# A change to a kernel

A Trainium2 kernel in raw Bass. Each change is traced through the code before it is run; then its result is given, and at the end why.

## The reference

~~~python
import numpy as np
import jax
import jax.numpy as jnp
def _softmax(x, axis=-1):
    return jax.nn.softmax(x, axis=axis)
def _gelu(x):
    return jax.nn.gelu(x, approximate=True)
def _silu(x):
    return jax.nn.silu(x)
def _sigmoid(x):
    return jax.nn.sigmoid(x)
def _layernorm(x, axis=-1, eps=1e-05):
    m = jnp.mean(x, axis=axis, keepdims=True)
    v = jnp.var(x, axis=axis, keepdims=True)
    return (x - m) / jnp.sqrt(v + eps)
def _scatter_add(tgt, idx, src, axis=0):
    return tgt.at[idx].add(src)
def _segment_sum(src, seg, n):
    return jax.ops.segment_sum(src, seg, n)
kernel_name = 'mk_xattn_ffn_d1_seqx_r8_4145a1'
def setup_inputs(seed: int=0):
    np.random.seed(seed)
    _w = jnp.asarray
    def _rec_inputs():
        import jax
        import jax.numpy as jnp
        _rk = jax.random.key(seed)
        x = 0.5 + 0.2887 * jax.random.normal(jax.random.fold_in(_rk, 1), (4, 256, 256), jnp.float32)
        _lenS = 256 - jax.random.randint(jax.random.fold_in(_rk, 7), (4,), 0, max(1, 256 // 4) + 1, jnp.int32)
        _lenS2 = 256 - jax.random.randint(jax.random.fold_in(_rk, 8), (4,), 0, max(1, 256 // 4) + 1, jnp.int32)
        _ctx_512P = jax.random.normal(jax.random.fold_in(_rk, 11), (4, 16, 64), jnp.float32)
        _ctx_512c = jax.random.dirichlet(jax.random.fold_in(_rk, 511), 0.3 * jnp.ones((16,), jnp.float32), (4, 256))
        _ctx_512t = jnp.einsum('bsk,bkd->bsd', _ctx_512c, _ctx_512P)
        _ctx_512t = _ctx_512t * jax.lax.rsqrt(jnp.mean(jnp.square(_ctx_512t)) + 1e-12) * 0.953939
        ctx_512 = -0.000392918 + 0.999932 * (_ctx_512t + 0.3 * jax.random.normal(jax.random.fold_in(_rk, 611), (4, 256, 64), jnp.float32))
        return (x, ctx_512)
    x, ctx_512 = _rec_inputs()
    def _L0_xattn_setup():
        import jax, jax.numpy as jnp
        import numpy as np
        B, N, D = (16, 256, 64)
        H = 4
        TOP_K_RATIO = 0.3
        key = jax.random.key(seed)
        k1, k2, k3, k4 = jax.random.split(key, 4)
        h = jax.random.normal(k1, (B, N, D), dtype=jnp.float32)
        adj_raw = jax.random.uniform(k2, (B, N, N), dtype=jnp.float32)
        lim = 1.0 / np.sqrt(D)
        Wq = jax.random.uniform(k3, (D, D), minval=-lim, maxval=lim, dtype=jnp.float32)
        Wk = jax.random.uniform(k4, (D, D), minval=-lim, maxval=lim, dtype=jnp.float32)
        gamma_raw = jnp.float32(-0.85)
        return {'h': h, 'adj_raw': adj_raw, 'Wq': Wq, 'Wk': Wk, 'gamma_raw': gamma_raw}
    _L0_xattn_all = _L0_xattn_setup()
    _L0_xattn_in = {k: v for k, v in _L0_xattn_all.items() if k in ('Wq', 'Wk', 'gamma_raw')}
    del _L0_xattn_all
    def _L0_ffn_setup():
        import jax, jax.numpy as jnp
        import numpy as np
        B, S, H = (1, 64, 256)
        I = 192
        E = 32
        K = 4
        SCALE = 1.8
        key = jax.random.key(seed)
        ks = jax.random.split(key, 9)
        init = lambda k, shape: jax.random.normal(k, shape, jnp.float32) * (1.0 / np.sqrt(shape[-1]))
        return {'x': jax.random.normal(ks[0], (B, S, H), jnp.float32), 'router_w': init(ks[1], (E, H)), 'router_b': jnp.zeros((E,), jnp.float32), 'gate_w': init(ks[2], (E, I, H)), 'up_w': init(ks[3], (E, I, H)), 'down_w': init(ks[4], (E, H, I)), 'shared_gate_w': init(ks[5], (I, H)), 'shared_up_w': init(ks[6], (I, H)), 'shared_down_w': init(ks[7], (H, I))}
    _L0_ffn_all = _L0_ffn_setup()
    _L0_ffn_in = {k: v for k, v in _L0_ffn_all.items() if k in ('router_w', 'router_b', 'gate_w', 'up_w', 'down_w', 'shared_gate_w', 'shared_up_w', 'shared_down_w')}
    del _L0_ffn_all
    return {'x': x, 'ctx_512': ctx_512, 'L0_xattn_Wq': _L0_xattn_in['Wq'], 'L0_xattn_Wk': _L0_xattn_in['Wk'], 'L0_xattn_gamma_raw': _L0_xattn_in['gamma_raw'], 'L0_ffn_router_w': _L0_ffn_in['router_w'], 'L0_ffn_router_b': _L0_ffn_in['router_b'], 'L0_ffn_gate_w': _L0_ffn_in['gate_w'], 'L0_ffn_up_w': _L0_ffn_in['up_w'], 'L0_ffn_down_w': _L0_ffn_in['down_w'], 'L0_ffn_shared_gate_w': _L0_ffn_in['shared_gate_w'], 'L0_ffn_shared_up_w': _L0_ffn_in['shared_up_w'], 'L0_ffn_shared_down_w': _L0_ffn_in['shared_down_w']}
def reference(x, ctx_512, L0_xattn_Wq, L0_xattn_Wk, L0_xattn_gamma_raw, L0_ffn_router_w, L0_ffn_router_b, L0_ffn_gate_w, L0_ffn_up_w, L0_ffn_down_w, L0_ffn_shared_gate_w, L0_ffn_shared_up_w, L0_ffn_shared_down_w):
    import jax
    import jax.numpy as jnp
    def _L0_xattn_ref(h, adj_raw, Wq, Wk, gamma_raw):
        import jax, jax.numpy as jnp
        import numpy as np
        B, N, D = (16, 256, 64)
        H = 4
        TOP_K_RATIO = 0.3
        b, n, dm = h.shape
        d = dm // H
        Q = (h @ Wq.T).reshape(b, n, H, d).transpose(0, 2, 1, 3)
        K = (h @ Wk.T).reshape(b, n, H, d).transpose(0, 2, 1, 3)
        sim = jnp.einsum('bhnd,bhmd->bnm', Q, K) / (jnp.sqrt(jnp.float32(d)) * H)
        k = max(1, int(n * TOP_K_RATIO))
        topk_vals = jax.lax.top_k(sim, k)[0]
        threshold = topk_vals[:, :, -1:]
        sparse_mask = (sim >= threshold).astype(sim.dtype)
        A_learned = jax.nn.sigmoid(sim) * sparse_mask
        A_learned = (A_learned + jnp.swapaxes(A_learned, -1, -2)) * 0.5
        gamma = jax.nn.sigmoid(gamma_raw)
        return (1.0 - gamma) * adj_raw + gamma * A_learned
    def _L0_ffn_ref(x, router_w, router_b, gate_w, up_w, down_w, shared_gate_w, shared_up_w, shared_down_w):
        import jax, jax.numpy as jnp
        import numpy as np
        B, S, H = (1, 64, 256)
        I = 192
        E = 32
        K = 4
        SCALE = 1.8
        b, s, h = x.shape
        xf = x.reshape(-1, h).astype(jnp.float32)
        logits = xf @ router_w.T + router_b
        top_vals, top_idx = jax.lax.top_k(logits, K)
        rw = jax.nn.softmax(top_vals, axis=-1) * SCALE
        combine = jnp.einsum('tke,tk->te', jax.nn.one_hot(top_idx, E, dtype=xf.dtype), rw)
        g = jax.nn.silu(jnp.einsum('th,eih->tei', xf, gate_w))
        u = jnp.einsum('th,eih->tei', xf, up_w)
        routed = jnp.einsum('tei,ehi,te->th', g * u, down_w, combine)
        sg = jax.nn.silu(xf @ shared_gate_w.T)
        su = xf @ shared_up_w.T
        shared = sg * su @ shared_down_w.T
        return (routed + shared).reshape(b, s, h)
    x = x + _L0_xattn_ref(ctx_512, _layernorm(x, axis=-1), L0_xattn_Wq, L0_xattn_Wk, L0_xattn_gamma_raw)
    x = x + _L0_ffn_ref(_layernorm(x, axis=-1), L0_ffn_router_w, L0_ffn_router_b, L0_ffn_gate_w, L0_ffn_up_w, L0_ffn_down_w, L0_ffn_shared_gate_w, L0_ffn_shared_up_w, L0_ffn_shared_down_w)
    return x
_drawn_inputs = setup_inputs
def setup_inputs(seed=0):
    import zlib
    import numpy as np
    out = dict(_drawn_inputs(seed))
    spreads = {'L0_ffn_router_b': (0.0, 0.1)}
    factors = {}
    for name, (base, spread) in spreads.items():
        noise = np.random.default_rng([zlib.crc32(name.encode()), seed]).standard_normal(out[name].shape)
        drawn = base * np.exp(spread * noise) if base else spread * noise
        out[name] = jnp.asarray(drawn.astype(out[name].dtype))
    for name, factor in factors.items():
        out[name] = (out[name] * factor).astype(out[name].dtype)
    return out
~~~

## The kernel

This version passes the check below. Parts that the changes do not touch are left out, as marked.

~~~python
import concourse.bass as bass
from concourse import mybir
from contextlib import ExitStack
P = 128
NB, N, H, DC = 4, 256, 256, 64
TOK = NB * N
NJ = TOK // P
E, I, TOPK = 32, 192, 4
KTH = int(N * 0.3)
EPS = 1e-5
ROUTE_SCALE = 1.8
SIM_SCALE = 1.0 / 16.0
KH = H // P
IC = I // 2
GU = 2 * I
XW = H + 2 * TOPK
MAX_TILES = E + (TOK * TOPK - E) // P
MIN_TILES = TOK * TOPK // P
UNROLL = 4
LEAD = 3
GROUPS = -(-(MAX_TILES - 2) // UNROLL)
EARLY = (NB - 1) * 2
NCOL = 72
assert NCOL >= MAX_TILES + 4 and NCOL % 4 == 0
ROWS = TOK + P
NEG = -3.0e38
OHG = 8
WGRP = 4
FINAL = (((0, 4), (4, 8)), ((0, 2), (2, 4), (4, 6), (6, 7), (7, 8)))
def build(nc, x, ctx_wqk, gamma, router_w, router_b, w_gu, w_down, ws_gu, ws_down, out):
    f32, f16 = mybir.dt.float32, mybir.dt.float16
    i32, u32 = mybir.dt.int32, mybir.dt.uint32
    ALU = mybir.AluOpType
    ACT = mybir.ActivationFunctionType
    AX = mybir.AxisListType.X
    rows_dram = nc.dram_tensor("token_rows", (ROWS, XW), f32, kind="Internal").ap()
    acc_dram = [nc.dram_tensor(f"acc{a}", (ROWS, H), f32, kind="Internal").ap() for a in range(2)]
    ctx = ExitStack()
    with ctx:
        def sb(name, shape, dt=f32):
            return ctx.enter_context(nc.sbuf_tensor(name, shape, dt))
        def sem(name):
            return ctx.enter_context(nc.semaphore(name))
# ... lines 44 to 49 left out
        x_sb = sb("x_sb", [P, NJ, H])
        xg_sb = x_sb[:, 0:5, :].rearrange("p j h -> p (j h)")[:, 0:4 * XW].rearrange("p (u w) -> p u w", u=4)
        arena = sb("arena", [P, 4736])
# ... lines 53 to 58 left out
        a_sb = arena[:, 4224:4736].rearrange("p (i n) -> p i n", i=2)
# ... lines 60 to 72 left out
        xn_of = [xn_sb, y_sb]
        gu_cp = sb("gu_cp", [P, 2, GU])
        zero_sb = gu_cp[:, 1, 0:XW]
        ident = sb("ident", [P, P])
# ... lines 77 to 85 left out
        pidx = sb("pidx", [P, 1])
        gam = sb("gam", [P, 4])
        st1 = sb("st1", [P, NJ, 6])
        mv1 = sb("mv1", [P, NJ, 2])
        r1 = sb("r1", [P, 6, NJ])
        half = sb("half", [P, 1])
        st2 = sb("st2", [P, 2, 6])
        mv2 = sb("mv2", [P, 2, 2])
        r2 = sb("r2", [P, 5, 2])
        m8 = sb("m8", [P, 2, 8])
        v8 = sb("v8", [P, NJ, 8])
        i8 = sb("i8", [P, NJ, 8], u32)
        iw_sb = sb("iw_sb", [P, NJ, 2 * TOPK])
        idx_f, rw = iw_sb[:, :, 0:TOPK], iw_sb[:, :, TOPK:]
        ex = sb("ex", [P, NJ, TOPK])
        sm = sb("sm", [P, 3, NJ])
        cnt_i = sb("cnt_i", [P, 2, E], i32)
        ntl = work_sb[:, 0, 0:4 * E].rearrange("p (n e) -> p n e", e=E)
        first_h = ntl[:, 2, 0:E // 2].bitcast(f16)
# ... lines 105 to 121 left out
        pk = [ctx.enter_context(nc.psum_tensor(f"pk{n}", [P, 512], f32)) for n in range(8)]
        xnt_ps = [pk[4], pk[0]]
        l_ctx, l_gam, l_rt, l_ws = sem("l_ctx"), sem("l_gam"), sem("l_rt"), sem("l_ws")
        l_x = [sem(f"l_x{hf}") for hf in range(2)]
        l_w = [sem(f"l_w{n}") for n in range(2 * E // WGRP)]
        c_pool, c_dve, c_ready = sem("c_pool"), sem("c_dve"), sem("c_ready")
        qk_mm, qk_ev = sem("qk_mm"), sem("qk_ev")
        sim_mm, sim_ev, sig_ev, sig_rdy, masked = sem("sim_mm"), sem("sim_ev"), sem("sig_ev"), sem("sig_rdy"), sem("masked")
        gam_rdy, st1_rdy, pre_rdy, pool_ch = sem("gam_rdy"), sem("st1_rdy"), sem("pre_rdy"), sem("pool_ch")
        chain_k = [sem(f"chain_k{i}") for i in range(5)]
        dve_ch = sem("dve_ch")
        at_mm, x1_rdy, st2_rdy, xn_rdy = sem("at_mm"), sem("x1_rdy"), sem("st2_rdy"), sem("xn_rdy")
        xnt_mm, xnt_ev, lg_mm, lg_ev = sem("xnt_mm"), sem("xnt_ev"), sem("lg_mm"), sem("lg_ev")
        sgu_mm, sgu_ev, sh_rdy, sht_mm, sht_ev = sem("sgu_mm"), sem("sgu_ev"), sem("sh_rdy"), sem("sht_mm"), sem("sht_ev")
        sy_mm, sy_ev, sacc, xa_rdy = sem("sy_mm"), sem("sy_ev"), sem("sacc"), sem("xa_rdy")
        d_rows = [[sem(f"d_rows{b}{i}") for i in range(2)] for b in range(2)]
        d_acc = [sem("d_acc"), sem("d_acc_last")]
        d_zero, d_choices = sem("d_zero"), sem("d_choices")
        v_rdy, ex_rdy, oh_rdy, rank_mm = sem("v_rdy"), sem("ex_rdy"), sem("oh_rdy"), sem("rank_mm")
        ed_rdy, et_mm, slots_rdy, rw_rdy, toh_rdy, tab_mm = (sem(n) for n in ("ed_rdy", "et_mm", "slots_rdy", "rw_rdy", "toh_rdy", "tab_mm"))
        tab_rdy, soh_rdy, tok_rdy = sem("tab_rdy"), sem("soh_rdy"), sem("tok_rdy")
        g_done = [sem(f"g_done{u}") for u in range(UNROLL)]
# ... lines 144 to 152 left out
        block = ctx.enter_context(nc.Block())
        @block.sync
        def _(sp):
            sp.dma_start(cw_sb, ctx_wqk).then_inc(l_ctx, 16)
            for hf in range(2):
                j0 = hf * NJ // 2
                sp.dma_start(x_sb[:, j0:j0 + NJ // 2, :], x[j0 * P:(j0 + NJ // 2) * P, :].rearrange("(j p) h -> p j h", p=P)).then_inc(l_x[hf], 16)
            sp.dma_start(gam[:, 0:1], gamma.to_broadcast([P, 1])).then_inc(l_gam, 16)
            sp.dma_start(rw_sb[:, :], router_w).then_inc(l_rt, 16)
# ... lines 162 to 168 left out
            def weights(n0, n1):
                for n in range(n0, n1):
                    e0 = n * WGRP
                    if n == E // WGRP - 1:
                        sp.wait_ge(masked, 2 * NB - 2)
                    sp.dma_start(wgu_sb[:, e0:e0 + WGRP, :], w_gu[:, e0:e0 + WGRP, :]).then_inc(l_w[2 * n], 16)
                    sp.dma_start(wd_sb[:, e0:e0 + WGRP, :], w_down[:, e0:e0 + WGRP, :]).then_inc(l_w[2 * n + 1], 16)
            def store_residual(b):
                for i in range(2):
                    n = 2 * b + i
                    sp.wait_ge(sacc, n + 1)
                    sp.dma_start(acc_dram[0][n * P:(n + 1) * P, :], x_sb[:, n, :]).then_inc(d_acc[b // (NB - 1)], 16)
            weight_groups = (2, 5, 7, 8, 8)
            weights(0, weight_groups[0])
            for b in range(NB):
                for i in range(2):
                    n = 2 * b + i
                    sp.wait_ge(xn_rdy, n + 1)
                    sp.dma_start(rows_dram[n * P:(n + 1) * P, 0:H], xn_of[b % 2][:, i, :]).then_inc(d_rows[b % 2][i], 16)
                weights(weight_groups[b], weight_groups[b + 1])
                if b:
# ... lines 190 to 196 left out
            def pieces(t, c0, c1):
                return t[c0 * P:c1 * P, :].rearrange("(j p) h -> p j h", p=P)
# ... lines 199 to 207 left out
        def _(pool):
            pool.memset(zero_sb, 0.0).then_inc(c_ready, 1)
            pool.memset(half[:, :], -0.5).then_inc(c_pool, 1)
            pool.memset(ident[:, :], 0.0).then_inc(c_pool, 1)
            pool.memset(ones_h[:, :], 1.0).then_inc(c_pool, 1)
            pool.memset(ones_f[:, :], 1.0).then_inc(c_pool, 1)
            pool.memset(zero_i[:, :], 0).then_inc(c_pool, 1)
            pool.iota(iota_i, [[1, P]], base=0, channel_multiplier=0).then_inc(c_pool, 1)
            pool.iota(pidx_i[:, :], [[P, NJ]], base=0, channel_multiplier=1).then_inc(c_pool, 1)
            pool.wait_ge(c_ready, 1)
            for a in range(2):
                pool.dma_start(acc_dram[a][TOK:ROWS, :], gu_cp[:, 1, 0:H]).then_inc(sc_done[a], 16)
            pool.wait_ge(c_pool, 7)
            pool.affine_select(out=ident[:, :], in_=ident[:, :], compare_op=ALU.not_equal, fill=1.0, base=0,
                               pattern=[[-1, P]], channel_multiplier=1).then_inc(c_pool, 1)
            pool.affine_select(out=before_h[:, :], in_=ones_h[:, :], compare_op=ALU.is_gt, fill=0.0, base=0,
                               pattern=[[1, P]], channel_multiplier=-1).then_inc(c_pool, 1)
            pool.tensor_copy(iota_f[:, :], iota_i).then_inc(c_pool, 1)
            pool.tensor_copy(iota_h[:, :], iota_i).then_inc(c_pool, 1)
            pool.tensor_copy(pidx[:, :], pidx_i[:, 0:1]).then_inc(c_pool, 1)
            pool.tensor_scalar(tok1[:, :], pidx_i[:, :], 1.0, None, ALU.add).then_inc(c_pool, 1)
            pool.tensor_scalar(pad_row[:, :], pidx_i[:, 0:1], float(TOK + 1), None, ALU.add).then_inc(c_pool, 1)
            pool.wait_ge(gam_rdy, 1)
            pool.tensor_scalar(gam[:, 2:3], gam[:, 1:2], -1.0, 1.0, ALU.mult, ALU.add).then_inc(c_pool, 1)
            pool.tensor_scalar(gam[:, 3:4], gam[:, 1:2], 0.5, None, ALU.mult).then_inc(c_pool, 1)
            pool.wait_ge(c_pool, 16)
            pool.tensor_copy(iota_rep[:, :, :], iota_f[:, 0:NCOL].rearrange("p (t o) -> p t o", o=1).to_broadcast([P, NCOL, OHG])).then_inc(c_pool, 1)
            chain = [0]
            def link(ins):
                chain[0] += 1
                ins.then_inc(pool_ch, 1)
                pool.wait_ge(pool_ch, chain[0])
            def rstd(t, mean, var, n):
                link(pool.tensor_scalar(t[:, 0, :], var, EPS, None, ALU.add))
                pool.tensor_scalar(t[:, 4, :], mean, -1.0, None, ALU.mult)
                link(pool.tensor_tensor(out=t[:, 1, :], in0=t[:, 0, :], in1=half[:, 0:1].to_broadcast([P, n]), op=ALU.pow))
                link(pool.tensor_tensor(out=t[:, 2, :], in0=t[:, 1, :], in1=t[:, 1, :], op=ALU.mult))
                link(pool.tensor_tensor(out=t[:, 3, :], in0=t[:, 2, :], in1=t[:, 0, :], op=ALU.mult))
                link(pool.tensor_scalar(t[:, 2, :], t[:, 3, :], -0.5, 1.5, ALU.mult, ALU.add))
                link(pool.tensor_tensor(out=t[:, 1, :], in0=t[:, 1, :], in1=t[:, 2, :], op=ALU.mult))
            def scale_sigmoid(b):
                for i in range(2):
                    pool.wait_ge(sig_ev, 2 * b + i + 1)
                    pool.tensor_scalar(sig_sb[:, i, :], sig_sb[:, i, :], gam[:, 3:4], None, ALU.mult).then_inc(sig_rdy, 1)
            scale_sigmoid(0)
            pool.wait_ge(st1_rdy, 1)
            rstd(r1, mv1[:, :, 0], mv1[:, :, 1], NJ)
            link(pool.tensor_scalar(r1[:, 5, :], r1[:, 1, :], gam[:, 2:3], None, ALU.mult))
            link(pool.tensor_tensor(out=r1[:, 3, :], in0=r1[:, 5, :], in1=r1[:, 4, :], op=ALU.mult))
            link(pool.tensor_scalar(r1[:, 2, :], r1[:, 5, :], 1.0, None, ALU.add))
            for j in range(NJ):
                pool.tensor_scalar(x_sb[:, j, :], x_sb[:, j, :], r1[:, 2, j:j + 1], r1[:, 3, j:j + 1],
                                   ALU.mult, ALU.add).then_inc(pre_rdy, 1)
            def add_shared(b):
                for i in range(2):
                    n = 2 * b + i
                    pool.wait_ge(sy_ev, n + 1)
                    pool.tensor_tensor(out=x_sb[:, n, :], in0=x_sb[:, n, :], in1=gu_cp[:, i, 0:H], op=ALU.add).then_inc(sacc, 1)
            def add_attention(b):
                for i in range(2):
                    pool.wait_ge(masked, 2 * b + i + 1)
                    pool.tensor_tensor(out=x_sb[:, 2 * b + i, :], in0=x_sb[:, 2 * b + i, :], in1=a_sb[:, i, :],
                                       op=ALU.add).then_inc(xa_rdy, 1)
            def shared_hidden(b):
                for i in range(2):
                    n = 2 * b + i
                    pool.wait_ge(sgu_ev, n + 1)
                    if n >= 2:
                        pool.wait_ge(sht_mm, n - 1)
                    link(pool.tensor_tensor(out=h_sb[:, i, :], in0=gu_cp[:, i, 0:I], in1=sg_sb[:, i, :], op=ALU.mult))
                    pool.tensor_tensor(out=h_sb[:, i, :], in0=h_sb[:, i, :], in1=gu_cp[:, i, I:GU], op=ALU.mult).then_inc(sh_rdy, 1)
            pool.wait_ge(pre_rdy, NJ)
            add_attention(0)
            for b in range(NB):
                pool.wait_ge(st2_rdy, b + 1)
                rstd(r2, mv2[:, :, 0], mv2[:, :, 1], 2)
                for i in range(2):
                    if b > 1:
                        pool.wait_ge(xnt_mm, 2 * b - 3 + i)
                        pool.wait_ge(d_rows[b % 2][i], 16 * (b // 2))
                    pool.tensor_scalar(xn_of[b % 2][:, i, :], x_sb[:, 2 * b + i, :], r2[:, 4, i:i + 1], r2[:, 1, i:i + 1],
                                       ALU.add, ALU.mult).then_inc(xn_rdy, 1)
                if b + 1 < NB:
                    scale_sigmoid(b + 1)
                if b:
                    add_shared(b - 1)
                if b + 1 < NB:
                    add_attention(b + 1)
                shared_hidden(b)
            add_shared(NB - 1)
            def gather(rows, u):
                pool.indirect_dma_start(xg_sb[:, u, :], None, rows_dram,
                                        bass.IndirectOffsetOnAxis(ap=rows.bitcast(u32), axis=0)).then_inc(g_done[u], 16)
            pool.wait_ge(d_zero, 16 * (NJ + 1))
            pool.wait_ge(d_choices, 16)
            for i in range(2):
                for b in range(2):
# ... lines 305 to 315 left out
            def slot(g, k):
                h, v = k // 2, (k + 5) % UNROLL
                if k % 2 == 0:
                    pool.wait_ge(t_mm, g * UNROLL + k + 3)
                    pool.tensor_tensor(out=ring_row[:, h, :], in0=slot_row[:, bass.ds(g * UNROLL + k, 7)],
                                       in1=zero_i[:, :].to_broadcast([P, 7]), op=ALU.add).then_inc(row_cp, 1)
                pool.wait_ge(t_mm, g * UNROLL + k + 2)
                pool.wait_ge(w_rdy, g * UNROLL + k + 2)
# ... lines 324 to 330 left out
                pool.indirect_dma_start(acc_dram[k % 2],
                                        bass.IndirectOffsetOnAxis(ap=ring_row[:, h, k % 2:k % 2 + 1].bitcast(u32), axis=0),
                                        y_sb[:, k % 2, :], None, compute_op=ALU.add).then_inc(sc_done[k % 2], 16)
                if k % 2:
                    pool.sem_clear(row_cp)
            def last_two(k):
                pool.tensor_tensor(out=last_row[:, :], in0=slot_row[:, bass.ds(full, 2)],
                                   in1=zero_i[:, :].to_broadcast([P, 2]), op=ALU.add).then_inc(last_cp, 1)
                for i in range(2):
                    a = (k + i) % 2
                    pool.wait_ge(y_ev, full + (2 + i))
                    pool.wait_ge(sc_done[a], ((full + (2 + i)) >> 1) * 16)
                    pool.sem_inc(issued, 1)
                    pool.wait_ge(last_cp, 1)
                    pool.indirect_dma_start(acc_dram[a], bass.IndirectOffsetOnAxis(ap=last_row[:, i:i + 1].bitcast(u32), axis=0),
                                            y_sb[:, a, :], None, compute_op=ALU.add).then_inc(sc_done[a], 16)
            with pool.Fori(0, GROUPS) as g:
                with pool.If(g * UNROLL < full):
# ... lines 349 to 367 left out
        def _(act):
            def qk_copy(b):
                for m, dst in enumerate((qt_sb, kt_sb)):
                    act.wait_ge(qk_mm, 2 * b + 2)
                    act.activation(dst[:, b * N:(b + 1) * N], pk[4 + b][0:DC, m * N:(m + 1) * N], ACT.Copy).then_inc(qk_ev, 1)
            def sim_copy(b):
                for i in range(2):
                    act.wait_ge(sim_mm, 2 * b + i + 1)
                    if b > 1:
                        act.wait_ge(masked, 2 * b - 3 + i)
                    act.activation(s_sb[b % 2][:, i, :], pk[1 + i][:, 0:N], ACT.Copy).then_inc(sim_ev, 1)
            def sim_sigmoid(b):
                for i in range(2):
                    if b:
                        act.wait_ge(masked, 2 * b - 1 + i)
                    act.activation(sig_sb[:, i, :], pk[1 + i][:, 0:N], ACT.Sigmoid, scale=SIM_SCALE).then_inc(sig_ev, 1)
            def shared_out(b):
                for i in range(2):
                    n = 2 * b + i
                    act.wait_ge(sht_mm, n + 1)
                    act.activation(ht_sb[:, i, :], pk[6 + i][0:IC, 0:2 * P], ACT.Copy).then_inc(sht_ev, 1)
                for i in range(2):
                    n = 2 * b + i
                    act.wait_ge(sy_mm, n + 1)
                    act.activation(gu_cp[:, i, 0:H], pk[6 + i][:, 2 * P:2 * P + H], ACT.Copy).then_inc(sy_ev, 1)
            def token_numbers(j0, j1):
                act.wait_ge(c_pool, 16)
                for j in range(j0, j1):
                    act.wait_ge(soh_rdy, j + 1)
                    tile = slot_oh[:, j * TOPK:(j + 1) * TOPK, :]
                    act.activation(tile, tile, ACT.Copy, scale=tok1[:, j:j + 1]).then_inc(tok_rdy, 1)
            qk_copy(0)
            sim_copy(0)
            qk_copy(1)
            sim_sigmoid(0)
            act.wait_ge(l_gam, 16)
            act.activation(gam[:, 1:2], gam[:, 0:1], ACT.Sigmoid).then_inc(gam_rdy, 1)
            sim_copy(1)
            qk_copy(2)
            qk_copy(3)
            for b in range(NB):
                if b + 1 < NB:
                    sim_sigmoid(b + 1)
                if b + 2 < NB:
                    sim_copy(b + 2)
                if b:
                    shared_out(b - 1)
                for i in range(2):
                    n = 2 * b + i
                    act.wait_ge(xnt_mm, n + 1)
                    if n >= 2:
                        act.wait_ge(sgu_mm, n - 1)
                    act.activation(xt_sb[:, i, :], xnt_ps[i][:, 0:KH * P], ACT.Copy).then_inc(xnt_ev, 1)
                if b == NB - 1:
                    token_numbers(0, 2)
# ... lines 423 to 426 left out
                for i in range(2):
                    n = 2 * b + i
                    act.wait_ge(sgu_mm, n + 1)
                    if n >= 2:
                        act.wait_ge(sacc, n - 1)
                    act.activation(sg_sb[:, i, :], pk[6 + i][:, 0:I], ACT.Sigmoid)
                    act.activation(gu_cp[:, i, :], pk[6 + i][:, 0:GU], ACT.Copy).then_inc(sgu_ev, 1)
                    if n == NJ - 2:
                        token_numbers(2, 4)
            act.wait_ge(v_rdy, 1)
            act.activation(ex[:, :, :], ex[:, :, :], ACT.Exp).then_inc(ex_rdy, 1)
            shared_out(NB - 1)
            token_numbers(4, EARLY)
            act.preload_act_table(ACT.Silu)
            for t in range(2):
                act.wait_ge(g_mm, t + 1)
                act.activation(sg_sb[:, t, :], pk[2 + t][:, 0:I], ACT.Silu).then_inc(g_silu, 1)
            act.wait_ge(ht_mm, 1)
            act.activation(ht_sb[:, 0, :], pk[4][0:IC, 0:2 * P], ACT.Copy).then_inc(ht_ev, 1)
            act.sem_inc(y_ev, 1)
            full = act.value_load(full_i[0:1, 0:1], min_val=MIN_TILES - 2, max_val=MAX_TILES - 2)
            def slot(g, k):
# ... lines 449 to 451 left out
                act.wait_ge(ht_mm, g * UNROLL + k + 2)
                act.activation(ht_sb[:, (k + 1) % 2, :], pk[4 + (k + 1) % 2][0:IC, 0:2 * P], ACT.Copy).then_inc(ht_ev, 1)
                act.wait_ge(y_mm, g * UNROLL + k + 1)
                act.wait_ge(w_rdy, g * UNROLL + k + 1)
                if k < 2:
                    act.wait_ge(sc_done[k % 2], g * (8 * UNROLL) + 16)
                else:
                    act.wait_ge(sc_done[k % 2], g * (8 * UNROLL) + 32)
                act.activation(y_sb[:, k % 2, :], pk[6 + k % 2][:, 0:H], ACT.Copy, scale=wslot[:, k:k + 1]).then_inc(y_ev, 1)
            def last_two(k):
                act.wait_ge(ht_mm, full + 2)
                act.activation(ht_sb[:, (k + 1) % 2, :], pk[4 + (k + 1) % 2][0:IC, 0:2 * P], ACT.Copy).then_inc(ht_ev, 1)
                for i in range(2):
                    a, u = (k + i) % 2, (k + i) % UNROLL
                    act.wait_ge(y_mm, full + (1 + i))
                    act.wait_ge(w_rdy, full + (1 + i))
                    act.wait_ge(sc_done[a], ((full + (2 + i)) >> 1) * 16)
                    act.activation(y_sb[:, a, :], pk[6 + a][:, 0:H], ACT.Copy, scale=wslot[:, u:u + 1]).then_inc(y_ev, 1)
            with act.Fori(0, GROUPS) as g:
                with act.If(g * UNROLL < full):
# ... lines 472 to 488 left out
        def _(dve):
# ... lines 490 to 499 left out
            count = [0] * 5
            def link(ins):
                chain[0] += 1
                ins.then_inc(dve_ch, 1)
                dve.wait_ge(dve_ch, chain[0])
            def step(i, make):
                if count[i]:
                    dve.wait_ge(chain_k[i], count[i])
                count[i] += 1
                make().then_inc(chain_k[i], 1)
            def x1(b):
                dve.wait_ge(at_mm, b + 1)
                dve.wait_ge(xa_rdy, 2 * b + 2)
                dve.wait_ge(c_pool, 16)
                for i in range(2):
                    j = 2 * b + i
                    last = dve.tensor_tensor(out=x_sb[:, j, :], in0=pk[3][:, i * N:(i + 1) * N], in1=x_sb[:, j, :], op=ALU.add)
                chain[0] += 1
                last.then_inc(dve_ch, 1)
                dve.wait_ge(dve_ch, chain[0])
                if b:
                    dve.wait_ge(xn_rdy, 2 * b)
                for i in range(2):
                    last = dve.bn_stats(st2[:, i, :], x_sb[:, 2 * b + i, :])
                link(last)
                for i in range(2):
                    last = dve.bn_aggr(mv2[:, i, :], st2[:, i, :])
                last.then_inc(st2_rdy, 1)
            def router(b):
                dve.wait_ge(lg_mm, 2 * b + 2)
                for i in range(2):
                    last = dve.max(v8[:, 2 * b + i, :], pk[5][:, i * E:(i + 1) * E])
                link(last)
                for i in range(2):
                    last = dve.max_index(i8[:, 2 * b + i, :], v8[:, 2 * b + i, :], pk[5][:, i * E:(i + 1) * E])
                last.then_inc(lg_ev, 1)
            full = (KTH - 1) // 8
            for b in range(NB):
                for r in range(full + 1):
# ... lines 539 to 543 left out
                            src = s_sb[b % 2][:, i, :]
                        else:
                            src = work_sb[:, i, :]
                        step(i, lambda: dve.max(m8[:, i, :], src))
                    if r < full:
                        for i in range(2):
                            src = s_sb[b % 2][:, i, :] if r == 0 else work_sb[:, i, :]
                            step(i, lambda: dve.match_replace(out=work_sb[:, i, :], in_to_replace=m8[:, i, :],
                                                              in_values=src, imm_value=NEG))
                    if b and r == 3:
                        x1(b - 1)
                    if b and r == 9:
                        router(b - 1)
                kth = (KTH - 1) % 8
                for i in range(2):
                    dve.wait_ge(chain_k[i], count[i])
                    dve.wait_ge(sig_rdy, 2 * b + i + 1)
                    if b:
                        dve.wait_ge(at_mm, b)
                        dve.wait_ge(xa_rdy, 2 * b)
                    dve.scalar_tensor_tensor(out=a_sb[:, i, :], in0=s_sb[b % 2][:, i, :], scalar=m8[:, i, kth:kth + 1],
                                             in1=sig_sb[:, i, :], op0=ALU.is_ge, op1=ALU.mult).then_inc(masked, 1)
            def one_hots(j0, j1):
                n = j1 - j0
                link(dve.tensor_copy(idx_f[:, j0:j1, :], i8[:, j0:j1, 0:TOPK]))
                iota_b = iota_f[:, 0:E].rearrange("p (j k e) -> p j k e", j=1, k=1).to_broadcast([P, n, TOPK, E])
                idx_b = idx_f[:, j0:j1, :].rearrange("p j (k o) -> p j k o", o=1).to_broadcast([P, n, TOPK, E])
                dve.tensor_tensor(out=onehot[:, j0 * TOPK:j1 * TOPK, :].rearrange("p (j k) e -> p j k e", k=TOPK), in0=iota_b, in1=idx_b,
                                  op=ALU.is_equal).then_inc(oh_rdy, 1)
            def rank_products(j0, j1, rank_ps):
                rank_b = rank_ps.rearrange("p (j o e) -> p j o e", o=1, e=E).to_broadcast([P, j1 - j0, TOPK, E])
                oh = onehot[:, j0 * TOPK:j1 * TOPK, :].rearrange("p (j k) e -> p j k e", k=TOPK)
                return dve.tensor_tensor(out=prod[:, j0 * TOPK:j1 * TOPK, :].rearrange("p (j k) e -> p j k e", k=TOPK),
                                         in0=oh, in1=rank_b, op=ALU.mult)
            def rank_sums(c0, c1):
                return dve.reduce_sum(sl_f[:, c0:c1], prod[:, c0:c1, :], axis=AX)
            def rank_integers(c0, c1):
                return dve.tensor_copy(sl_i[:, 0, c0:c1], sl_f[:, c0:c1])
            def rank_parts(c0, c1):
                dve.tensor_scalar(sl_i[:, 1, c0:c1], sl_i[:, 0, c0:c1], P - 1, None, ALU.bitwise_and)
                return dve.tensor_scalar(sl_i[:, 2, c0:c1], sl_i[:, 0, c0:c1], 7, None, ALU.logical_shift_right)
            def rank_floats(c0, c1):
                return dve.tensor_copy(sl_p[:, :, c0:c1], sl_i[:, 1:3, c0:c1])
            def slot_one_hots(c0, c1):
                for c in range(c0, c1):
                    if c < EARLY * TOPK:
                        last = dve.tensor_scalar(slot_oh[:, c, :], iota_h[:, :], sl_p[:, 0, c:c + 1], None, ALU.is_equal)
                    else:
                        last = dve.tensor_scalar(slot_oh[:, c, :], iota_h[:, :], sl_p[:, 0, c:c + 1], tok1[:, c // TOPK:c // TOPK + 1],
                                                 ALU.is_equal, ALU.mult)
                    if c % TOPK == TOPK - 1:
                        last.then_inc(soh_rdy, 1)
# ... lines 596 to 637 left out
            dve.tensor_tensor(out=rw, in0=ex[:, :, :], in1=sm[:, 2, :].rearrange("p (j o) -> p j o", o=1).to_broadcast([P, NJ, TOPK]),
                              op=ALU.mult).then_inc(rw_rdy, 1)
            dve.wait_ge(chain_k[2], count[2])
            dve.wait_ge(c_pool, 17)
            for q in range(NJ * TOPK // OHG):
                tile_b = sl_t[:, q * OHG:(q + 1) * OHG].rearrange("p (o c) -> p o c", o=1).to_broadcast([P, NCOL, OHG])
                dve.tensor_tensor(out=tile_oh[:, q, :, :], in0=iota_rep[:, :, :], in1=tile_b, op=ALU.is_equal).then_inc(toh_rdy, 1)
            link(dve.tensor_scalar(srank[:, 0, :], ntl[:, 1, :], pidx[:, 0:1], 0.0, ALU.is_le, ALU.add, accum_out=ecol[:, :]))
            dve.tensor_scalar(ediag[:, :], ident[:, 0:NCOL], ecol[:, 0:1], None, ALU.mult).then_inc(ed_rdy, 1)
            dve.tensor_scalar(full_i[:, :], ntl[:, 1, E - 1:E], -2.0, None, ALU.add)
            dve.wait_ge(tab_mm, 1)
# ... lines 649 to 656 left out
            def weights_of(expert_col, u):
                dve.scalar_tensor_tensor(out=srank[:, u, 0:TOPK], in0=xg_sb[:, u, H:H + TOPK], scalar=expert_col,
                                         in1=xg_sb[:, u, H + TOPK:XW], op0=ALU.is_equal, op1=ALU.mult,
                                         accum_out=wslot[:, u:u + 1]).then_inc(w_rdy, 1)
            def rows_out(k):
                dve.tensor_copy(xt_sb[:, k % 2, :], pk[k % 2][:, 0:KH * P]).then_inc(t_ev, 1)
            def gated(k):
                dve.tensor_tensor(out=h_sb[:, k % 2, :], in0=pk[2 + k % 2][:, I:GU], in1=sg_sb[:, k % 2, :],
                                  op=ALU.mult).then_inc(h_rdy, 1)
# ... lines 666 to 677 left out
            def slot(g, k):
                u = (k + 3) % UNROLL
                dve.wait_ge(t_mm, g * UNROLL + k + 4)
                rows_out(k + 1)
                dve.wait_ge(g_silu, g * UNROLL + k + 3)
                dve.wait_ge(ht_mm, g * UNROLL + k + 1)
                gated(k)
                dve.wait_ge(g_done[u], g * 16 + 16 * ((k + 3) // UNROLL + 1))
                dve.wait_ge(y_ev, g * UNROLL + k + 1)
                weights_of(etile[:, bass.ds(g * UNROLL + k + 3, 1)], u)
# ... lines 688 to 698 left out
            for c, (j0, j1) in enumerate(FINAL[1]):
                dve.wait_ge(f_ld[1][c], 16)
                dve.tensor_tensor(out=fin[:, 0, j0:j1, :], in0=fin[:, 0, j0:j1, :], in1=fin[:, 1, j0:j1, :],
                                  op=ALU.add).then_inc(f_add, 1)
        @block.tensor
        def _(pe):
            pe.wait_ge(l_ctx, 16)
            def qk(b):
                for m in range(2):
                    pe.matmul(pk[4 + b][0:DC, m * N:(m + 1) * N], wqk_sb[:, m * DC:(m + 1) * DC], ctx_sb[:, b * N:(b + 1) * N],
                              start=True, stop=True).then_inc(qk_mm, 1)
            def sims(b):
                pe.wait_ge(qk_ev, 2 * b + 2)
                for i in range(2):
                    if b:
                        pe.wait_ge(sig_ev, 2 * b - 1 + i)
                    r0 = (2 * b + i) * P
                    pe.matmul(pk[1 + i][:, 0:N], qt_sb[:, r0:r0 + P], kt_sb[:, b * N:(b + 1) * N],
                              start=True, stop=True).then_inc(sim_mm, 1)
            def shared_out(b):
                for i in range(2):
                    pe.wait_ge(sh_rdy, 2 * b + i + 1)
                    pe.wait_ge(sgu_ev, 2 * b + i + 1)
                    for c in range(2):
                        last = pe.transpose(pk[6 + i][0:IC, c * P:(c + 1) * P], h_sb[:, i, c * IC:(c + 1) * IC], ident[:, :])
                    last.then_inc(sht_mm, 1)
                for i in range(2):
                    n = 2 * b + i
                    pe.wait_ge(sht_ev, n + 1)
                    for c in range(2):
                        last = pe.matmul(pk[6 + i][:, 2 * P:2 * P + H], ht_sb[:, i, c * P:(c + 1) * P], wsd_sb[:, c * H:(c + 1) * H],
                                         start=c == 0, stop=c == 1)
                    last.then_inc(sy_mm, 1)
# ... lines 732 to 748 left out
            def ranks_late():
                pe.wait_ge(oh_rdy, 2)
                late = NJ - EARLY
                for k in range(TOPK):
                    pe.matmul(pk[2][:, 0:late * E], before_h[:, :], oh[:, EARLY:NJ, k, :], start=False, stop=False, skip_group_check=True)
                for j in range(late):
                    for k in range(TOPK):
                        last = pe.matmul(pk[2][:, (j + 1) * E:(late + 1) * E].rearrange("p (m e) -> p m e", e=E), ones_h[:, :],
                                         oh[:, EARLY + j:EARLY + j + 1, k, :].to_broadcast([P, late - j, E]), start=False,
                                         stop=(j == late - 1 and k == TOPK - 1), skip_group_check=True)
                last.then_inc(rank_mm, 1)
            def transpose_a(b):
                pe.wait_ge(masked, 2 * b + 2)
                if b:
                    pe.wait_ge(st2_rdy, b)
                for i in range(2):
                    for c in range(2):
                        last = pe.transpose(pk[3][:, i * N + c * P:i * N + (c + 1) * P], a_sb[:, c, i * P:(i + 1) * P], ident[:, :])
                last.then_inc(at_mm, 1)
            qk(0)
            sims(0)
            qk(1)
            sims(1)
            qk(2)
            qk(3)
            pe.wait_ge(c_pool, 16)
            transpose_a(0)
            for b in range(NB):
                if b + 2 < NB:
                    sims(b + 2)
                if b == NB - 1:
                    ranks_early()
                if b:
                    shared_out(b - 1)
                for i in range(2):
                    n = 2 * b + i
                    pe.wait_ge(xn_rdy, n + 1)
                    if b:
                        pe.wait_ge(xnt_ev, n - 1)
# ... lines 788 to 795 left out
                    pe.wait_ge(xnt_ev, 2 * b + i + 1)
                    for c in range(KH):
                        last = pe.matmul(pk[5][:, i * E:(i + 1) * E], xt_sb[:, i, c * P:(c + 1) * P], rw_sb[:, c * E:(c + 1) * E],
                                         start=False, stop=c == KH - 1)
                    last.then_inc(lg_mm, 1)
                pe.wait_ge(l_ws, 32)
                for i in range(2):
                    n = 2 * b + i
                    if i and b + 1 < NB:
                        transpose_a(b + 1)
                    if n == NJ - 1:
                        ranks_late()
                    if b:
                        pe.wait_ge(sy_ev, n - 1)
                    for c in range(KH):
                        last = pe.matmul(pk[6 + i][:, 0:GU], xt_sb[:, i, c * P:(c + 1) * P], wsgu_sb[:, c * GU:(c + 1) * GU],
                                         start=c == 0, stop=c == KH - 1)
                    last.then_inc(sgu_mm, 1)
            shared_out(NB - 1)
# ... lines 815 to 823 left out
            pe.wait_ge(ed_rdy, 1)
            pe.matmul(pk[5][:, 0:NCOL], ones_h[:, :], ediag[:, :], start=True, stop=True).then_inc(et_mm, 1)
            for _ in range(3):
                pe.matmul(pk[4][:, :], ident[:, :], wsgu_sb[:, 0:512], start=True, stop=True)
            for s in l_w:
                pe.wait_ge(s, 16)
            def rows_t(k, u):
                for c in range(KH):
                    last = pe.transpose(pk[k % 2][:, c * P:(c + 1) * P], xg_sb[:, u, c * P:(c + 1) * P], ident[:, :])
                last.then_inc(t_mm, 1)
            def gate_up(k, e):
                for c in range(KH):
                    last = pe.matmul(pk[2 + k % 2][:, 0:GU], xt_sb[:, k % 2, c * P:(c + 1) * P],
                                     wgu_sb[:, bass.ds(e, 1), c * GU:(c + 1) * GU], start=c == 0, stop=c == KH - 1)
                last.then_inc(g_mm, 1)
            def h_t(k):
                for c in range(2):
                    last = pe.transpose(pk[4 + k % 2][0:IC, c * P:(c + 1) * P], h_sb[:, k % 2, c * IC:(c + 1) * IC], ident[:, :])
                last.then_inc(ht_mm, 1)
            def down(k, e):
                for c in range(2):
                    last = pe.matmul(pk[6 + k % 2][:, 0:H], ht_sb[:, k % 2, c * P:(c + 1) * P],
                                     wd_sb[:, bass.ds(e, 1), c * H:(c + 1) * H], start=c == 0, stop=c == 1)
                last.then_inc(y_mm, 1)
            def experts(t):
                two = pe.value_load(etwo_i[0:1, t:t + 1] if isinstance(t, int) else etwo_i[0:1, bass.ds(t, 1)], min_val=0, max_val=E * E - 1)
                return (two >> 5) & (E - 1), two & (E - 1)
# ... lines 851 to 883 left out
            def last_two(k):
                if k == 0:
                    of[0], of[1] = experts(full)[0], experts(full + 1)[0]
                pe.wait_ge(h_rdy, full + 2)
                pe.wait_ge(ht_ev, full)
                h_t(k + 1)
                for i in range(2):
                    pe.wait_ge(ht_ev, full + (1 + i))
                    pe.wait_ge(y_ev, full + i)
                    down(k + i, of[k + i])
# ... lines 894 to 912 left out
def kernel(x, ctx_512, L0_xattn_Wq, L0_xattn_Wk, L0_xattn_gamma_raw, L0_ffn_router_w, L0_ffn_router_b,
# ... lines 914 to 918 left out
    def chunks(w, k):
        return np.ascontiguousarray(w.T.reshape(-1, k, w.shape[0]).transpose(1, 0, 2).reshape(k, -1))
# ... lines 921 to 937 left out
    args = [nc.dram_tensor(n, a.shape, mb.dt.from_np(a.dtype), kind="ExternalInput").ap() for n, a in arrays.items()]
    out = nc.dram_tensor("out_dram", (TOK, H), mb.dt.float32, kind="ExternalOutput").ap()
# ... lines 940 to 943 left out
~~~

## The check

Each version is built for the chip and then run in the instruction-level simulator with its race detector on. The run must end, and the outputs must be finite and agree with the reference within bounds. A version can fail by a data race, a semaphore race, a deadlock, NaN or inf, wrong values, a read of memory that it has not written, or a refusal by the build. The simulator fills memory that was never written with NaN and refuses most reads of bytes that still belong to an earlier tile.

## Change 1, to the kernel above

~~~diff
--- before.py
+++ after.py
@@ -92,6 +92,10 @@
         st2 = sb("st2", [P, 2, 6])
         mv2 = sb("mv2", [P, 2, 2])
         r2 = sb("r2", [P, 5, 2])
+        sum2 = sb("sum2", [P, 2])
+        nmean2 = sb("nmean2", [P, 2])
+        sq2 = sb("sq2", [P, 2])
+        squares = arena[:, 0:2 * H]
         m8 = sb("m8", [P, 2, 8])
         v8 = sb("v8", [P, NJ, 8])
         i8 = sb("i8", [P, NJ, 8], u32)
@@ -131,6 +135,7 @@
         chain_k = [sem(f"chain_k{i}") for i in range(5)]
         dve_ch = sem("dve_ch")
         at_mm, x1_rdy, st2_rdy, xn_rdy = sem("at_mm"), sem("x1_rdy"), sem("st2_rdy"), sem("xn_rdy")
+        act_ch = sem("act_ch")
         xnt_mm, xnt_ev, lg_mm, lg_ev = sem("xnt_mm"), sem("xnt_ev"), sem("lg_mm"), sem("lg_ev")
         sgu_mm, sgu_ev, sh_rdy, sht_mm, sht_ev = sem("sgu_mm"), sem("sgu_ev"), sem("sh_rdy"), sem("sht_mm"), sem("sht_ev")
         sy_mm, sy_ev, sacc, xa_rdy = sem("sy_mm"), sem("sy_ev"), sem("sacc"), sem("xa_rdy")
@@ -237,9 +242,8 @@
                 chain[0] += 1
                 ins.then_inc(pool_ch, 1)
                 pool.wait_ge(pool_ch, chain[0])
-            def rstd(t, mean, var, n):
-                link(pool.tensor_scalar(t[:, 0, :], var, EPS, None, ALU.add))
-                pool.tensor_scalar(t[:, 4, :], mean, -1.0, None, ALU.mult)
+            def rstd(t, var, scale, n):
+                link(pool.tensor_scalar(t[:, 0, :], var, scale, EPS, ALU.mult, ALU.add))
                 link(pool.tensor_tensor(out=t[:, 1, :], in0=t[:, 0, :], in1=half[:, 0:1].to_broadcast([P, n]), op=ALU.pow))
                 link(pool.tensor_tensor(out=t[:, 2, :], in0=t[:, 1, :], in1=t[:, 1, :], op=ALU.mult))
                 link(pool.tensor_tensor(out=t[:, 3, :], in0=t[:, 2, :], in1=t[:, 0, :], op=ALU.mult))
@@ -251,7 +255,8 @@
                     pool.tensor_scalar(sig_sb[:, i, :], sig_sb[:, i, :], gam[:, 3:4], None, ALU.mult).then_inc(sig_rdy, 1)
             scale_sigmoid(0)
             pool.wait_ge(st1_rdy, 1)
-            rstd(r1, mv1[:, :, 0], mv1[:, :, 1], NJ)
+            pool.tensor_scalar(r1[:, 4, :], mv1[:, :, 0], -1.0, None, ALU.mult)
+            rstd(r1, mv1[:, :, 1], 1.0, NJ)
             link(pool.tensor_scalar(r1[:, 5, :], r1[:, 1, :], gam[:, 2:3], None, ALU.mult))
             link(pool.tensor_tensor(out=r1[:, 3, :], in0=r1[:, 5, :], in1=r1[:, 4, :], op=ALU.mult))
             link(pool.tensor_scalar(r1[:, 2, :], r1[:, 5, :], 1.0, None, ALU.add))
@@ -277,22 +282,27 @@
                     link(pool.tensor_tensor(out=h_sb[:, i, :], in0=gu_cp[:, i, 0:I], in1=sg_sb[:, i, :], op=ALU.mult))
                     pool.tensor_tensor(out=h_sb[:, i, :], in0=h_sb[:, i, :], in1=gu_cp[:, i, I:GU], op=ALU.mult).then_inc(sh_rdy, 1)
             pool.wait_ge(pre_rdy, NJ)
-            add_attention(0)
             for b in range(NB):
                 pool.wait_ge(st2_rdy, b + 1)
-                rstd(r2, mv2[:, :, 0], mv2[:, :, 1], 2)
+                if b < NB - 1:
+                    neg_mean = nmean2
+                    rstd(r2, sq2[:, :], 1.0 / H, 2)
+                else:
+                    neg_mean = r2[:, 4, :]
+                    pool.tensor_scalar(neg_mean, mv2[:, :, 0], -1.0, None, ALU.mult)
+                    rstd(r2, mv2[:, :, 1], 1.0, 2)
                 for i in range(2):
                     if b > 1:
                         pool.wait_ge(xnt_mm, 2 * b - 3 + i)
                         pool.wait_ge(d_rows[b % 2][i], 16 * (b // 2))
-                    pool.tensor_scalar(xn_of[b % 2][:, i, :], x_sb[:, 2 * b + i, :], r2[:, 4, i:i + 1], r2[:, 1, i:i + 1],
+                    pool.tensor_scalar(xn_of[b % 2][:, i, :], x_sb[:, 2 * b + i, :], neg_mean[:, i:i + 1], r2[:, 1, i:i + 1],
                                        ALU.add, ALU.mult).then_inc(xn_rdy, 1)
                 if b + 1 < NB:
                     scale_sigmoid(b + 1)
                 if b:
                     add_shared(b - 1)
-                if b + 1 < NB:
-                    add_attention(b + 1)
+                if b == NB - 2:
+                    add_attention(NB - 1)
                 shared_hidden(b)
             add_shared(NB - 1)
             def gather(rows, u):
@@ -396,6 +406,19 @@
                     act.wait_ge(soh_rdy, j + 1)
                     tile = slot_oh[:, j * TOPK:(j + 1) * TOPK, :]
                     act.activation(tile, tile, ACT.Copy, scale=tok1[:, j:j + 1]).then_inc(tok_rdy, 1)
+            chain = [0]
+            def x1_out(b):
+                act.wait_ge(at_mm, b + 1)
+                for i in range(2):
+                    act.activation(x_sb[:, 2 * b + i, :], pk[3][:, i * N:(i + 1) * N], ACT.Copy, accum_out=sum2[:, i:i + 1]).then_inc(x1_rdy, 1)
+                act.wait_ge(x1_rdy, 2 * b + 2)
+                if b:
+                    act.wait_ge(xn_rdy, 2 * b)
+                act.activation(nmean2[:, :], sum2[:, :], ACT.Copy, scale=-1.0 / H).then_inc(act_ch, 1)
+                act.wait_ge(act_ch, b + 1)
+                for i in range(2):
+                    last = act.activation(squares[:, i * H:(i + 1) * H], x_sb[:, 2 * b + i, :], ACT.Square, bias=nmean2[:, i:i + 1], accum_out=sq2[:, i:i + 1])
+                last.then_inc(st2_rdy, 1)
             qk_copy(0)
             sim_copy(0)
             qk_copy(1)
@@ -405,6 +428,7 @@
             sim_copy(1)
             qk_copy(2)
             qk_copy(3)
+            x1_out(0)
             for b in range(NB):
                 if b + 1 < NB:
                     sim_sigmoid(b + 1)
@@ -433,6 +457,8 @@
                     act.activation(gu_cp[:, i, :], pk[6 + i][:, 0:GU], ACT.Copy).then_inc(sgu_ev, 1)
                     if n == NJ - 2:
                         token_numbers(2, 4)
+                    if i == 0 and b + 1 < NB - 1:
+                        x1_out(b + 1)
             act.wait_ge(v_rdy, 1)
             act.activation(ex[:, :, :], ex[:, :, :], ACT.Exp).then_inc(ex_rdy, 1)
             shared_out(NB - 1)
@@ -509,16 +535,13 @@
                 make().then_inc(chain_k[i], 1)
             def x1(b):
                 dve.wait_ge(at_mm, b + 1)
-                dve.wait_ge(xa_rdy, 2 * b + 2)
-                dve.wait_ge(c_pool, 16)
+                dve.wait_ge(xa_rdy, 2)
                 for i in range(2):
                     j = 2 * b + i
                     last = dve.tensor_tensor(out=x_sb[:, j, :], in0=pk[3][:, i * N:(i + 1) * N], in1=x_sb[:, j, :], op=ALU.add)
                 chain[0] += 1
                 last.then_inc(dve_ch, 1)
                 dve.wait_ge(dve_ch, chain[0])
-                if b:
-                    dve.wait_ge(xn_rdy, 2 * b)
                 for i in range(2):
                     last = dve.bn_stats(st2[:, i, :], x_sb[:, 2 * b + i, :])
                 link(last)
@@ -550,8 +573,6 @@
                             src = s_sb[b % 2][:, i, :] if r == 0 else work_sb[:, i, :]
                             step(i, lambda: dve.match_replace(out=work_sb[:, i, :], in_to_replace=m8[:, i, :],
                                                               in_values=src, imm_value=NEG))
-                    if b and r == 3:
-                        x1(b - 1)
                     if b and r == 9:
                         router(b - 1)
                 kth = (KTH - 1) % 8
@@ -560,7 +581,6 @@
                     dve.wait_ge(sig_rdy, 2 * b + i + 1)
                     if b:
                         dve.wait_ge(at_mm, b)
-                        dve.wait_ge(xa_rdy, 2 * b)
                     dve.scalar_tensor_tensor(out=a_sb[:, i, :], in0=s_sb[b % 2][:, i, :], scalar=m8[:, i, kth:kth + 1],
                                              in1=sig_sb[:, i, :], op0=ALU.is_ge, op1=ALU.mult).then_inc(masked, 1)
             def one_hots(j0, j1):
@@ -757,13 +777,23 @@
                                          oh[:, EARLY + j:EARLY + j + 1, k, :].to_broadcast([P, late - j, E]), start=False,
                                          stop=(j == late - 1 and k == TOPK - 1), skip_group_check=True)
                 last.then_inc(rank_mm, 1)
-            def transpose_a(b):
+            def attend(b):
+                if b:
+                    pe.wait_ge(x1_rdy, 2 * b)
+                if b < NB - 1:
+                    pe.wait_ge(pre_rdy, 2 * b + 2)
+                    for i in range(2):
+                        pe.matmul(pk[3][:, i * N:(i + 1) * N], ident[:, :], x_sb[:, 2 * b + i, :], start=True, stop=False, skip_group_check=True)
                 pe.wait_ge(masked, 2 * b + 2)
-                if b:
-                    pe.wait_ge(st2_rdy, b)
-                for i in range(2):
+                for i in range(2):
+                    if b < NB - 1:
+                        pe.matmul(pk[3][:, i * N:(i + 1) * N], ident[:, :], a_sb[:, i, :], start=False, stop=False, skip_group_check=True)
                     for c in range(2):
-                        last = pe.transpose(pk[3][:, i * N + c * P:i * N + (c + 1) * P], a_sb[:, c, i * P:(i + 1) * P], ident[:, :])
+                        at, block = pk[3][:, i * N + c * P:i * N + (c + 1) * P], a_sb[:, c, i * P:(i + 1) * P]
+                        if b < NB - 1:
+                            last = pe.matmul(at, block, ident[:, :], start=False, stop=True, skip_group_check=True)
+                        else:
+                            last = pe.transpose(at, block, ident[:, :])
                 last.then_inc(at_mm, 1)
             qk(0)
             sims(0)
@@ -772,7 +802,7 @@
             qk(2)
             qk(3)
             pe.wait_ge(c_pool, 16)
-            transpose_a(0)
+            attend(0)
             for b in range(NB):
                 if b + 2 < NB:
                     sims(b + 2)
@@ -802,7 +832,7 @@
                 for i in range(2):
                     n = 2 * b + i
                     if i and b + 1 < NB:
-                        transpose_a(b + 1)
+                        attend(b + 1)
                     if n == NJ - 1:
                         ranks_late()
                     if b:
~~~

### Trace

1. The hunks, in order.
- Tiles `sum2`, `nmean2`, `sq2`, each [P, 2], and a view `squares = arena[:, 0:2 * H]`.
- Semaphore `act_ch`.
- `rstd` takes a scale and no longer writes `t[:, 4, :]`; the r1 call writes `r1[:, 4, :]` beforehand.
- Pool: `add_attention(0)` is removed and only `add_attention(NB - 1)` stays, at b = 2; b < 3 normalizes with `nmean2`/`sq2`, b = 3 with `mv2`.
- ScalarE: `x1_out(b)` for b = 0, 1, 2 copies `pk[3]` into `x_sb`, with sums and squares; it increments `x1_rdy`, `act_ch`, `st2_rdy`.
- VectorE: `x1` keeps `xa_rdy` at 2 and loses its `c_pool` and `xn_rdy` waits; the in-loop `x1(b - 1)` and one `xa_rdy` wait before `a_sb` go.
- TensorE: `attend` replaces `transpose_a`; for b < 3 it puts x, a and a transposed into `pk[3]` by matmuls.

2. Constants and space. The new tiles hold 24 bytes of data per partition, and `squares` adds none. What lies at `arena[:, 0:512]` is in left-out lines, so whether `squares` overlaps something live stays undecided.

3. `rstd`. With `sq2` holding sums of squared deviations, `var, scale, EPS` gives sq2/256 + 1e-5. For r1 and b = 3 the scale is 1.0. Is `t[:, 4, :]` used without being written? `r1[:, 4, :]` is written just before `rstd`, ahead of six linked GpSimd instructions and the product that reads it. `neg_mean` at b = 3 is the same slice of `r2`, written ahead of its six links. For b < 3 the reader uses `nmean2`. These GpSimd instructions work per partition, and each core serves the same partitions in all of them, so the cross-core staleness warned of by the Trainium skill's GPSIMD page does not arise.

4. ScalarE's `x1_out`. At b = 0 it waits `at_mm >= 1`, makes two copies (`x1_rdy` 2), waits for 2, forms `nmean2`, waits `act_ch >= 1`, then squares. At b = 1 the values are 2, 4, 2; at b = 2 they are 3, 6, 3. Can `nmean2` be overwritten while GpSimd reads it? `act.wait_ge(xn_rdy, 2 * b)` precedes the write, and GpSimd has by then also consumed `sq2`. `sum2` is rewritten by the next trip's copies only after the earlier `act_ch` wait. Only the second Square increments `st2_rdy`; the Trainium skill's tensor engine page gives ScalarE a strict FIFO queue, so the first does not trail it in issue, and the simulator sees both on one engine. A claim of full completion order goes a little past that page, so this item closes on the queue rule alone.

5. `st2_rdy` now has two incrementers. Could VectorE's one for b = 3 satisfy GpSimd's wait for 3? VectorE's `x1(3)` needs `xa_rdy >= 2`, which comes from `add_attention(NB - 1)`, issued in GpSimd's trip b = 2 after `pool.wait_ge(st2_rdy, b + 1)` with value 3. So the fourth increment follows that wait. This closes.

6. The removed waits. VectorE's write of `a_sb` at b = 1, 2, 3 still waits `at_mm >= b`; for batches 0 to 2 only TensorE reads `a_sb`, so `xa_rdy` is not needed. The lost `c_pool` wait in `x1`: VectorE waits `sig_rdy`, which GpSimd raises in `scale_sigmoid`, after its own `pool.wait_ge(c_pool, 16)`, so the constants are ordered. `st2` and `mv2` are written once if `x1` runs only for b = 3; the call itself is in left-out lines.

7. Deadlock. Middle trip: ScalarE's `x1_out(2)` sits at b = 1, i = 0, after `sgu_ev` reaches 3. It needs `at_mm` 3. TensorE issues `attend(2)` after the gate product for n = 2, needing `x1_rdy` 4, `pre_rdy` 6 and `masked` 6. `masked` 6 needs `sig_rdy` 6, for which GpSimd's trip b = 1 needs `st2_rdy` 2 and `sig_ev` 6, both issued earlier by ScalarE. The last trip, `attend(3)`, needs `x1_rdy` 6 and `masked` 8; `scale_sigmoid(3)` follows `st2_rdy` 3. First trip: `attend(0)` needs `pre_rdy` 2 and `masked` 2, neither of which depends on `x1_out(0)`. No cycle appears in the printed lines.

8. Data order on `x_sb` and `pk[3]`. ScalarE's write of `x_sb` tile 2b+i comes after `at_mm`, hence after TensorE's reads and, through `pre_rdy`, after GpSimd's scaling. `attend(b)` rewrites `pk[3]` only after `x1_rdy >= 2 * b`, when ScalarE has copied out. VectorE's `x1(3)` waits `at_mm` 4. This closes.

9. Products in `attend`. `ident` is symmetric, so `ident` as stationary passes x and a through. `pe.matmul(at, block, ident[:, :])` gives the transposed block: column block c of rows i takes `a_sb[:, c, i * P:(i + 1) * P]`, as the transpose did. Operands are SBUF, output is fp32 PSUM of 256 or 128 columns. The local name `block` shadows nothing used inside.

10. Accumulation state of `pk[3]`. It is [P, 512] fp32, 2 KiB, exactly one bank, all four quadrants. Do two `start=True` matmuls in it disturb each other? For b = 0, in issue order:
- i = 0, `start=True` on columns 0:256: bits of the whole bank cleared, then set on 0:256, data x tile 0.
- i = 1, `start=True` on columns 256:512: the whole bank is cleared again, including 0:256, then set on 256:512, data x tile 1.
- wait for `masked`.
- i = 0, a with `start=False` on 0:256: bits are clear, so a overwrites x tile 0 and sets the bits.
- two transposing matmuls with `start=False` on 0:128 and 128:256: bits are set, so they add.
- i = 1, a on 256:512: bits are set, so it adds to x tile 1.

The Trainium skill's PSUM page states this: `first_mm` clears the bits of the whole bank on the quadrants written, and an open group's next matmul without it overwrites, with no error. `skip_group_check=True` silences a check and changes no bit. The first loop issues both starts before either accumulation, so no schedule avoids it, TensorE matmuls running in program order.

11. Effect. Tiles n = 0, 2, 4 come out as a plus its transpose, without the scaled x; n = 1, 3, 5 are right, and n = 6, 7 use the old path. The same happens at b = 1 and b = 2, since each trip begins with both starts. The values are finite: `a_sb` is written everywhere, and the norm of a non-constant row plus EPS is finite. The residual, the normalized rows, the routing and the output of half of three batches then differ from the reference by about x itself.

12. Weighing. The erased partial sum in `pk[3]` is certain on every schedule and gives finite wrong output. The only thing that could come earlier is an unseen overlap of `squares` with live arena bytes, which the printed lines do not establish. The forecast is wrong values.

Verdict before the run: it gives wrong values (chance of passing: 3 in 100).

### Result

The version gave wrong values.

~~~text
output 0 (4, 256, 256): relative error 7.079e-01 (under 2e-2 is asked for); farthest at (0, 12, 216): -1.794240117073059 for 5.248768329620361
~~~

## Trying a fix

Steps 10 and 11 found this. The farthest element, (0, 12, 216), is batch 0, row 12, so it lies in token tile 0, which loses the scaled x. Relative error 7.079e-01 fits damage to half of three batches. One `start=True` per bank must serve both halves.

~~~diff
--- before.py
+++ after.py
@@ -784,5 +784,5 @@
                     pe.wait_ge(pre_rdy, 2 * b + 2)
                     for i in range(2):
-                        pe.matmul(pk[3][:, i * N:(i + 1) * N], ident[:, :], x_sb[:, 2 * b + i, :], start=True, stop=False, skip_group_check=True)
+                        pe.matmul(pk[3][:, i * N:(i + 1) * N], ident[:, :], x_sb[:, 2 * b + i, :], start=i == 0, stop=False, skip_group_check=True)
                 pe.wait_ge(masked, 2 * b + 2)
                 for i in range(2):
~~~

The i = 0 product clears the bits of all of `pk[3]` and sets them on columns 0:256. The i = 1 product finds clear bits on 256:512, overwrites stale data and sets them. Every later product then adds in both halves. No wait, count or byte of space changes. The remaining risk is a numerical or routing difference hidden by the large error, or `squares` over live arena bytes; the first run reported neither a race nor a deadlock, so both weigh little. Chance of passing: 93 in 100.

The patched version passed the check.

The run confirms that the changed start flag is enough for the simulator; the patched version was not run on a chip. The patch cures the fault and gives up no matmul, overlap or part of the change. In the try's cause, "must serve both halves" is too strong: finishing all sums of columns 0:256 before a second `start=True` would also keep them. The flag serves all three trips, b = 0, 1 and 2.

## Why change 1 failed

By the Trainium skill's PSUM page, `first_mm` clears the written bits, not the data, of the whole 2 KiB bank in the quadrants written, and a later matmul without it overwrites where a bit is clear. Before the change `transpose_a` put only transposes into `pk[3]`, none of which had to add to an earlier product, and VectorE added `x_sb` afterwards.

The page gives the rule as measured on trn2, with no error raised. A chip would lose the same partial sums (not run).

The trace in hindsight. The forecast was right. Step 10 decided it: at the second start "the whole bank is cleared again", then "a overwrites x tile 0".

Step 11 is false in "differ from the reference by about x itself": the term lost from the residual is the scaled x, x plus (1 - gamma) times its layer norm, and the output changes further through the second norm and the FFN. The printed worst gap is 5.249 + 1.794 = 7.043.

Steps 2, 5 and 6 rested on left-out lines (the arena's low columns, the `x1` call for b = 3) and step 4 on the queue rule. The patched version leaves `squares`, the semaphores and those calls as they were, and its pass settles these doubts for the simulator only.

To carry over. When a change opens accumulation groups over slices of one PSUM tile, compute whether the slices share a 2 KiB bank and quadrant. If they do, replay the written bits in issue order, since a second `start=True` there makes the first group's next `start=False` matmul overwrite.
